# A change to a kernel

A Trainium2 kernel in raw Bass. Each change is traced through the code before it is run; then its result is given, and at the end why.

## The inputs

From the reference program:

~~~python
kernel_name = 'mk_gnn_preln_d4_gnn_r64_228c9c'
~~~

The reference program's inputs, by name, type and shape:

~~~text
x: float32 [100000, 64]
src: int32 [25000]
dst: int32 [25000]
edge_attr_64: float32 [25000, 64]
L0_gnn_memory_weights: float32 [64]
L0_gnn_gru_w_ih: float32 [192, 64]
L0_gnn_gru_w_hh: float32 [192, 64]
L0_gnn_gru_b_ih: float32 [192]
L0_gnn_gru_b_hh: float32 [192]
L0_gnn_wt_w: float32 [4096, 64]
L0_gnn_wt_b: float32 [4096]
L0_gnn_gcn_bias: float32 [64]
L1_gnn_W1: float32 [64, 128]
L1_gnn_b1: float32 [128]
L1_gnn_W2: float32 [128, 64]
L1_gnn_b2: float32 [64]
L2_gnn_W_self: float32 [64, 64]
L2_gnn_W_neigh: float32 [64, 64]
L2_gnn_bias: float32 [64]
L3_gnn_W_att: float32 [4, 64, 64]
L3_gnn_a_src: float32 [4, 64]
L3_gnn_a_dst: float32 [4, 64]
L3_gnn_W_g: float32 [64, 64]
L3_gnn_b_g: float32 [64]
L3_gnn_W_w: float32 [128, 64]
L3_gnn_b_w: float32 [64]
~~~

## The kernel

This version passes the check below. Parts that the changes do not touch are left out, as marked.

~~~python
import numpy as np
import concourse.bass as bass
from concourse import mybir
F32 = mybir.dt.float32
I32 = mybir.dt.int32
ALU = mybir.AluOpType
ACT = mybir.ActivationFunctionType
AX = mybir.AxisListType
N, E, D = 100000, 25000, 64
P = 125
T = E // P
G = 5
GC = T // G
UC = 8
GU = GC // UC
NODES = N // P
STAGES = 5
# ... lines 18 to 24 stand in the diff
SLOPE = 0.2
BIG = 1e30
NOREP = 32768
_NORM = 8
def _turn(dense=False, **edge):
    chunk = {"dl": 32, "ds": 32, "df": 1, "dr": 1, "std": 4, "o": 2 * DU, "dve": 4 * _NORM} if dense else {}
    return {k: edge.get(k, 0) + chunk.get(k, 0) for k in {**edge, **chunk}}
TURN = {
# ... lines 33 to 48 stand in the diff
    def __init__(self):
        self.n, self.g, self.per, self.start = {name: 1 for name in COUNT_FROM_ONE}, None, {}, {}
    def add(self, name, k=1):
        self.n[name] = self.n.get(name, 0) + k
        return self.value(name)
# ... lines 54 to 59 stand in the diff
        got = {k: v - self.start.get(k, 0) for k, v in self.n.items() if v != self.start.get(k, 0)}
        assert got == {k: v for k, v in self.per.items() if v}, (got, self.per)
# ... lines 62 to 68 stand in the diff
    def sem(name):
        return nc.alloc_semaphore(name)
    node_tab = nc.dram_tensor("node_tab", (N, 2), F32, kind="Internal").ap()
    xt = nc.dram_tensor("xt", (E, D), F32, kind="Internal").ap()
    gt = nc.dram_tensor("gt", (E, D), F32, kind="Internal").ap()
    xt_v = xt.rearrange("(p t) d -> p t d", p=P)
    gt_v = gt.rearrange("(p t) d -> p t d", p=P)
    ea_v = a["edge_attr_64"].rearrange("(p t) d -> p t d", p=P)
    x_v = a["x"].rearrange("(p t) d -> p t d", p=P)
    out_v = out.rearrange("(p t) d -> p t d", p=P)
    Xs = sb("Xs", [P, T, D])
    Y = sb("Y", [128, T, D])
    tmpA = sb("tmpA", [P, GC, D])
# ... lines 82 to 89 stand in the diff
    dst_i = sb("dst_i", [P, T], I32)
    rep_i = sb("rep_i", [P, T], I32)
    sct_i = sb("sct_i", [P, T], I32)
    dstf = sb("dstf", [P, T])
    nextf = sb("nextf", [P, 1])
    next_i = sb("next_i", [P, 1], I32)
    same = sb("same", [P, T])
    notlast = sb("notlast", [P, T])
    infirst = sb("infirst", [P, T])
    inopen = sb("inopen", [P, T])
    dinvd = sb("dinvd", [P, T])
    dinvs = sb("dinvs", [P, T])
    invdeg = sb("invdeg", [P, T])
    S = sb("S", [P, T, HEADS])
    Sd = sb("Sd", [P, T, HEADS])
    Tg = sb("Tg", [P, T, 2])
    W8 = sb("W8", [P, T])
# ... lines 107 to 136 left out
    bwr = sb("bwr", [1, 3, D])
    epsc = sb("epsc", [P, 1])
    BF16 = mybir.dt.bfloat16
    ones_b = sb("ones_b", [3, P], BF16)
# ... lines 141 to 147 stand in the diff
    psO = [nc.alloc_psum_tensor(f"psO{i}", [128, 512], F32) for i in range(2)]
    psZ = nc.alloc_psum_tensor("psZ", [128, 512], F32)
    psS = nc.alloc_psum_tensor("psS", [128, 512], F32)
    s_in = sem("inputs_loaded")
# ... lines 152 to 164 left out
    s_part = sem("bias_parts_split")
    s_parts = sem("bias_parts_spread")
    s_tab = sem("node_table_written")
    s_gx = sem("src_rows_gathered")
    s_gt = sem("table_rows_gathered")
    s_gd = sem("dst_rows_gathered")
    s_xs = sem("dst_rows_stored")
    s_xl = sem("dst_rows_loaded")
    s_xu = sem("dst_rows_updated")
    s_ea = sem("edge_attr_loaded")
    s_var = sem("variances_ready")
    s_std = sem("roots_ready")
    s_h = sem("h_ready")
    s_hc = sem("h_copied")
    s_tr = sem("transposed")
# ... lines 180 to 182 left out
    s_o = sem("unit_ready")
    s_ou = sem("unit_used")
    s_am = sem("head_done")
    s_zu = sem("messages_used")
    s_dl = sem("dense_loaded")
    s_df = sem("dense_input_free")
    s_dr = sem("dense_result_ready")
    s_ds = sem("dense_result_stored")
# ... lines 191 to 197 left out
    s_g1 = sem("hop_rows_stored")
    s_out = sem("rows_scattered")
    PARTS = [(0, 120), (120, P)]
# ... lines 201 to 204 left out
    loads = [
        (src_i[:, :], a["src"].rearrange("(p t) -> p t", p=P)),
        (dst_i[:, :], a["dst"].rearrange("(p t) -> p t", p=P)),
# ... lines 208 to 220 left out
    for k, name in enumerate(("L3_gnn_a_src", "L3_gnn_a_dst")):
        loads.append((aB[:, k, :, :].rearrange("p h o -> p (h o)"),
                      a[name].rearrange("(a h) o -> a (h o)", a=1).to_broadcast([128, HEADS * D])))
    for k in range(2):
# ... lines 225 to 230 left out
            (wa[h, :, :], a["L3_gnn_W_att"].rearrange("h i o -> i h o")),
            (wg[h, :], a["L3_gnn_W_g"]),
            (BW[h, W_SELF, h], a["L2_gnn_W_self"]),
            (BW[h, W_NEIGH, h], a["L2_gnn_W_neigh"]),
# ... lines 235 to 242 stand in the diff
        return t[0:P, bass.ds(g * GC + lo, n)] if len(t.shape) == 2 else t[0:P, bass.ds(g * GC + lo, n), :]
    def pairs(t, c):
        return t[0:P, c:c + 2, :].rearrange("p a b -> p (a b)")
    def unit_rows(ps):
        return ps[0:P, :].rearrange("p (c d) -> p c d", d=D)
    with nc.Block() as block:
        @block.sync
        def _(sp):
            see = Seen()
            def await_(semaphore, count):
                sp.wait_ge(semaphore, count)
                sp.nop(nofuse=True)
            def dense_load(c):
                for lo, hi in PARTS:
                    sp.dma_start(din[lo:hi, :, :], x_v[lo:hi, bass.ts(c, DC), :]).then_inc(s_dl, 16)
# ... lines 258 to 266 stand in the diff
                sp.dma_start(dst, src, allow_slow_non_contiguous=True).then_inc(s_in, 16)
            for lo, hi in PARTS:
                sp.dma_start(node_tab.rearrange("(p n) c -> p (n c)", p=P)[lo:hi, :],
                             tmpA[lo:hi, 0:25, :].rearrange("p a b -> p (a b)")).then_inc(s_ds, 16)
            sp.wait_ge(s_part, 3)
            for k in range(3):
                sp.dma_start(parts_b[k:k + 1, :, :].rearrange("p a b -> p (a b)"), part[:, k, :]).then_inc(s_parts, 16)
            sp.wait_ge(s_set, 1)
            dense_load(0)
            def chunk(c, last=False):
                await_(s_df, see.add("df"))
                if not last:
                    dense_load(c + 1)
                await_(s_dr, see.add("dr"))
                dense_store(c)
            for phase, turns in (("rows", G), ("lone", LONE), ("table", G)):
                with sp.Fori(0, turns) as g:
                    see.enter(g, {"df": 1, "dr": 1})
                    chunk(g + FIRST_CHUNK[phase])
                    see.leave(turns)
            for stage in range(STAGES):
                if stage == 1:
                    sp.wait_ge(s_st, 1)
# ... lines 290 to 315 stand in the diff
            see = Seen()
            nc.gpsimd.memset(BW[:, :, :], 0.0).then_inc(s_preset, 1)
            nc.gpsimd.memset(next_i[:, :], -1).then_inc(s_preset, 1)
            nc.gpsimd.memset(tmpA[:, :, :], 0.0).then_inc(s_preset, 1)
            nc.gpsimd.memset(ones[:, :], 1.0).then_inc(s_preset, 1)
            nc.gpsimd.memset(BV[:, :, :], 0.0).then_inc(s_preset, 1)
# ... lines 322 to 328 stand in the diff
            nc.gpsimd.affine_select(out=ident[:, :], in_=ident[:, :], compare_op=ALU.not_equal, fill=1.0,
                                    base=0, pattern=[[-1, 128]], channel_multiplier=1).then_inc(s_preset, 1)
            def cut_carry_matrices():
                pool.wait_ge(s_kraw, 3)
# ... lines 333 to 337 left out
            def gather(dst, table, rows, index, t, s):
                nc.gpsimd.indirect_dma_start(dst, None, table, bass.IndirectOffsetOnAxis(ap=index[:, t:t + 1], axis=0),
                                             bounds_check=rows - 1, oob_is_err=False).then_inc(s, 16)
            def scatter(table, rows, index, t, src, s):
                nc.gpsimd.indirect_dma_start(table, bass.IndirectOffsetOnAxis(ap=index[:, t:t + 1], axis=0), src, None,
                                             bounds_check=rows - 1, oob_is_err=False).then_inc(s, 16)
# ... lines 344 to 346 left out
            for g in range(G):
                for t in columns(g):
                    gather(Xs[:, t, :], a["x"], N, src_i, t, s_gx)
# ... lines 350 to 353 left out
            pool.wait_ge(s_ds, 32)
            for t in range(T):
                scatter(node_tab, N, sct_i, t, Tg[:, t, :], s_tab)
            pool.wait_ge(s_tab, 16 * T)
            for g in range(G):
                for t in columns(g):
# ... lines 360 to 376 stand in the diff
                            gather(Xs[:, t, :], xt, E, rep_i, t, s_gx)
                        else:
                            gather(Y[0:P, t, :], gt, E, rep_i, t, s_gx)
                    pool.wait_ge(s_gx, 16 * GC * (stage * G + g + 1))
            pool.wait_ge(s_ds, 32 * (CHUNKS + 1))
# ... lines 382 to 389 stand in the diff
            def done(ins):
                ins.then_inc(s_pe, 1)
            pe.wait_ge(s_in, NLOAD)
            pe.wait_ge(s_preset, 10)
# ... lines 394 to 411 left out
            done(nc.tensor.matmul(psS[0:P, 320:321], Kc[:, :], invdeg[:, T - 1:T], start=True, stop=True))
# ... lines 413 to 415 left out
            def transposes(src, col, bank):
                for q in range(UC // 2):
                    last = nc.tensor.transpose(psT[bank][:, q * P:(q + 1) * P], pairs(src, col + 2 * q), ident[0:P, 0:P])
                last.then_inc(s_tr, 1)
            def bias(k, r):
                nc.tensor.matmul(psO[k % 2][0:P, :], ones_b[:, :], parts_b[:, r:r + 1, :].to_broadcast([3, UC, D]),
                                 start=True, stop=False)
            def free_result(k):
                n = see.add("o") - 1
                pe.wait_ge(s_ou, n if k == 0 else n - 1)
            def lin(src, col, n, w, r):
                pe.wait_ge(s_h, see.add("h"))
                for k in range(n + 1):
                    if k < n:
                        transposes(src, col + UC * k, k % 2)
                    if k >= 1:
# ... lines 432 to 434 left out
                        pe.wait_ge(s_ht, see.add("ht"))
                        for q in range(UC // 2):
                            last = nc.tensor.matmul(psO[u % 2][0:P, 128 * q:128 * q + 128], HT[:, u % 2, q * P:(q + 1) * P],
                                                    BW[:, w, :], start=False, stop=(q == UC // 2 - 1))
                        last.then_inc(s_o, 1)
            def score(src, n, v):
                pe.wait_ge(s_h, see.add("h"))
                for k in range(n + 1):
                    if k < n:
                        transposes(src, UC * k, k % 2)
                    if k >= 1:
                        u = k - 1
                        free_result(u)
                        pe.wait_ge(s_ht, see.add("ht"))
                        for q in range(UC // 2):
                            last = nc.tensor.matmul(psO[u % 2][0:P, 8 * q:8 * q + 8], HT[:, u % 2, q * P:(q + 1) * P],
                                                    BV[:, v, :], start=True, stop=True)
                        last.then_inc(s_o, 1)
            def back(u, r):
                free_result(u)
                pe.wait_ge(s_y, see.add("y"))
                for q in range(UC // 2):
                    last = nc.tensor.matmul(psO[u % 2][0:P, 128 * q:128 * q + 128], YT[:, u % 2, q * P:(q + 1) * P],
                                            ident[:, :], is_transpose=True, start=(q == 0), stop=(r is None and q == UC // 2 - 1))
                if r is not None:
                    last = nc.tensor.matmul(psO[u % 2][0:P, :], ones_b[:, :], parts_b[:, r:r + 1, :].to_broadcast([3, UC, D]),
                                            start=False, stop=True)
                last.then_inc(s_o, 1)
            def relu_units(src, col, n, r):
                pe.wait_ge(s_h, see.add("h"))
                for k in range(n + 2):
                    if k < n:
                        transposes(src, col + UC * k, k % 2)
                    if 1 <= k <= n:
                        u = k - 1
                        pe.wait_ge(s_ht, see.add("ht"))
# ... lines 471 to 474 left out
            def neigh_units(n):
                pe.wait_ge(s_h, see.add("h"))
                for u in range(n):
# ... lines 478 to 481 left out
                    pe.wait_ge(s_ht, see.add("ht", 2))
# ... lines 483 to 486 left out
            def mlp_units(n):
                pe.wait_ge(s_hc, see.add("hc"))
                transposes(tmpA, 0, 0)
                for u in range(n):
                    if u + 1 < n:
                        transposes(tmpA, UC * (u + 1), (u + 1) % 2)
                    pe.wait_ge(s_ht, see.add("ht"))
                    for z in range(2):
                        half = slice(64 * z, 64 * z + 64)
                        last = nc.tensor.matmul(psM[z][:, 0:4 * P], W1[half, :], HT[half, u % 2, 0:4 * P], start=True, stop=True)
                    last.then_inc(s_m, 1)
# ... lines 498 to 500 left out
                    for q in range(UC // 2):
                        for z in range(2):
                            last = nc.tensor.matmul(psO[u % 2][0:P, 128 * q + 64 * z:128 * q + 64 * z + 64],
                                                    YT[:, z, q * P:(q + 1) * P], W2[:, :], start=False,
                                                    stop=(q == UC // 2 - 1 and z == 1))
                    last.then_inc(s_o, 1)
            def messages(n):
                for u in range(n):
                    src = tmpA if u % 2 == 0 else tmpB
                    pe.wait_ge(s_h, see.add("h"))
                    for k in range(HEADS + 1):
                        if k < HEADS:
                            transposes(src, UC * k, k % 2)
                        if k >= 1:
                            h = k - 1
                            if h == 0:
                                pe.wait_ge(s_zu, see.add("zu") - 1)
                            pe.wait_ge(s_ht, see.add("ht"))
                            for q in range(UC // 2):
                                last = nc.tensor.matmul(psZ[0:P, 128 * q:128 * q + 128], HT[:, h % 2, q * P:(q + 1) * P],
                                                        BW[:, W_ATT + h, :], start=(h == 0 and q == 0),
                                                       stop=(h == HEADS - 1 and q == UC // 2 - 1))
                            last.then_inc(s_am, 1)
            def carries(kinds, stage):
                for kind in kinds:
                    pe.wait_ge(s_ct, see.add("ct"))
                    if kind == "sum":
                        last = nc.tensor.matmul(psS[0:P, 0:D], Kc[:, :], Y[0:P, T - 1, :], start=True, stop=True)
                    elif kind == "messages":
                        last = nc.tensor.matmul(psS[0:P, 0:D], Kc[:, :], Xs[:, T - 1, :], start=True, stop=True)
                    elif kind == "den":
                        last = nc.tensor.matmul(psS[0:P, 0:HEADS], Kc[:, :], Sd[:, T - 1, :], start=True, stop=True)
                    elif kind == "hold":
                        last = nc.tensor.matmul(psS[0:P, 0:HEADS], Bm[:, :], Sd[:, 0, :], start=True, stop=True)
                    else:
                        last = nc.tensor.matmul(psS[0:P, 0:HEADS * P], ones[0:P, 0:P], diag[:, :, :], start=True, stop=True)
                    last.then_inc(s_cp, 1)
            def dense():
                for half in range(2):
                    lin(dh, HC * half, HU, W_L0, BROW_DENSE)
                for half in range(2):
                    relu_units(dh, HC * half, HU, BROW_END)
            pe.wait_ge(s_parts, 48)
            CHUNK = {"h": 4, "ht": 2 * DU, "o": 2 * DU, "y": DU}
            def turn(chunk, **edge):
                return {k: edge.get(k, 0) + chunk.get(k, 0) for k in {**edge, **chunk}}
            with pe.Fori(0, G) as g:
                see.enter(g, turn(CHUNK, h=1, ht=GU, o=GU))
                lin(tmpA, 0, GU, W_L0, BROW_L0)
                dense()
                see.leave(G)
            for turns in (LONE, G):
                with pe.Fori(0, turns) as g:
                    see.enter(g, CHUNK)
                    dense()
# ... lines 556 to 573 stand in the diff
                       2: {"h": 1, "ht": 2 * GU, "y": GU, "o": GU}, 3: {"h": 1, "ht": GU, "o": GU},
                       4: {"h": 1, "ht": GU, "o": GU}}[stage]
                if stage == 1:
                    see.add("hc", G)
                with pe.Fori(0, G) as g:
                    see.enter(g, per)
                    if stage == 0:
                        lin(tmpA, 0, GU, W_L0, BROW_L0)
                    elif stage == 1:
                        mlp_units(GU)
                    elif stage == 2:
                        neigh_units(GU)
                    elif stage == 3:
                        score(tmpA, GU, 1)
                    else:
                        lin(tmpA, 0, GU, W_HOP, BROW_END)
                    see.leave(G)
# ... lines 591 to 593 left out
        def _(act):
# ... lines 595 to 604 left out
            nc.scalar.activation(dinvd[:, :], dinvd[:, :], ACT.Sqrt).then_inc(s_act, 1)
            act.wait_ge(s_pe, 14)
            def evac(bank):
                act.wait_ge(s_tr, see.add("tr"))
                nc.scalar.activation(HT[:, bank, 0:4 * P], psT[bank][:, 0:4 * P], ACT.Copy).then_inc(s_ht, 1)
            def free_transposed(k):
                n = see.add("o") - 1
                act.wait_ge(s_o, n if k == 0 else n - 1)
# ... lines 613 to 634 left out
            def mlp_units(n):
                for k in range(n + 1):
# ... lines 637 to 639 left out
                    if k >= 1:
                        act.wait_ge(s_m, see.add("m"))
                        o = see.value("o") - (2 if k < n else 1)
                        act.wait_ge(s_o, o)
                        for z in range(2):
                            last = nc.scalar.activation(YT[:, z, 0:4 * P], psM[z][:, 0:4 * P], ACT.Relu, bias=b1c[:, 0:1])
                        last.then_inc(s_y, 1)
            def messages(n):
                for u in range(n):
                    for h in range(HEADS):
                        m = see.add("am") - 1
                        if u == 0 and h == 0:
                            act.wait_ge(s_o, see.value("o"))
                        act.wait_ge(s_am, m if h == 0 else m - 1)
                        evac(h % 2)
            def roots(n):
                act.wait_ge(s_var, see.add("var"))
                nc.scalar.activation(sm[:, 5, 0:n], sm[:, 2, 0:n], ACT.Sqrt, bias=epsc[:, 0:1], scale=1.0 / D).then_inc(s_std, 1)
            def copy_h(dst, src):
                nc.scalar.activation(dst, src, ACT.Copy).then_inc(s_hc, 1)
            def dense(first=True):
                if first:
                    roots(HC)
                    roots(HC)
                see.add("h", 4)
                lin(HU)
                lin(HU)
                roots(HC)
                roots(HC)
                relu_units(HU)
                relu_units(HU)
            CHUNK = {"h": 4, "tr": 2 * DU, "o": 2 * DU, "m": DU, "var": 4}
            def turn(chunk, **edge):
                return {k: edge.get(k, 0) + chunk.get(k, 0) for k in {**edge, **chunk}}
            with act.Fori(0, G) as g:
                see.enter(g, turn(CHUNK, h=1, tr=GU, o=GU, var=1))
                roots(GC)
                act.wait_ge(s_h, see.add("h"))
                copy_h(cols(Y, g), tmpA[:, :, :])
                roots(HC)
                roots(HC)
                lin(GU)
                dense(False)
                see.leave(G)
            with act.Fori(0, LONE) as g:
                see.enter(g, CHUNK)
                dense()
                see.leave(LONE)
            with act.Fori(0, G) as g:
                see.enter(g, turn(CHUNK, gt=16 * GC))
                act.wait_ge(s_gt, see.add("gt", 16 * GC))
                nc.scalar.activation(cols(dinvs, g), Tg[:, bass.ts(g, GC), 1], ACT.Sqrt, bias=ones[0:P, 0:1]).then_inc(s_std, 1)
                dense()
# ... lines 693 to 716 stand in the diff
                       4: {"h": 1, "tr": GU, "o": GU}}[stage]
                if stage == 1:
                    act.wait_ge(s_sum, 2)
                with act.Fori(0, G) as g:
                    see.enter(g, per)
                    if stage in (0, 2, 3):
                        roots(GC)
                    if stage == 1:
                        act.wait_ge(s_tr, see.value("tr"))
                        copy_h(tmpA[:, :, :], cols(Y, g))
# ... lines 727 to 733 left out
                    see.leave(G)
# ... lines 735 to 738 left out
        def _(dve):
# ... lines 740 to 746 left out
            def step(ins):
                chain(ins)
                settle()
            marks = {"gate": (0, s_gate), "set": (1, s_set), "df": (2, s_df), "dr": (3, s_dr), "ct": (4, s_ct),
                     "sum": (5, s_sum), "xu": (6, s_xu), "st": (7, s_st), "fix": (8, s_fix)}
            see.add("gate", 2)
            def mark(name):
                k, semaphore = marks[name]
                n = see.add(name)
                if not isinstance(n, int) or n > 1:
                    dve.wait_ge(semaphore, n - 1)
                v.memset(mcol[:, k:k + 1], 0.0).then_inc(semaphore, 1)
            dve.wait_ge(s_in, NLOAD)
            dve.wait_ge(s_preset, 10)
            step(v.tensor_tensor(gru[:, 0:3, :], gru[:, 0:3, :], gru[:, 3:4, :].to_broadcast([64, 3, D]), ALU.mult))
            step(v.tensor_reduce(gsm[:, 6:9], gru[:, 0:3, :], AX.X, ALU.add))
            step(v.tensor_tensor(gsm[:, 6:9], gsm[:, 6:9], gsm[:, 0:3], ALU.add))
            v.tensor_tensor(gsm[:, 9:11], gsm[:, 6:8], gsm[:, 3:5], ALU.add).then_inc(s_gate, 1)
            dve.wait_ge(s_act, 1)
            step(v.tensor_tensor(gsm[:, 11:12], gsm[:, 9:10], gsm[:, 5:6], ALU.mult))
# ... lines 767 to 769 left out
            step(v.tensor_scalar(gsm[:, 10:11], gsm[:, 10:11], -1.0, 1.0, ALU.mult, ALU.add))
            step(v.tensor_tensor(gsm[:, 11:12], gsm[:, 11:12], gsm[:, 10:11], ALU.mult))
            v.tensor_scalar(diag[0:64, 0, 0:64], ident[0:64, 0:64], gsm[:, 11:12], None, ALU.mult).then_inc(s_um, 1)
            chain(v.tensor_copy(dstf[:, :], dst_i[:, :]))
# ... lines 774 to 778 left out
            v.tensor_scalar(diag[:, 2, :], ident[0:P, 0:P], dstf[:, T - 1:T], None, ALU.mult).then_inc(s_ids, 1)
            chain(v.tensor_tensor(same[:, 1:T], dstf[:, 1:T], dstf[:, 0:T - 1], ALU.is_equal))
# ... lines 781 to 789 left out
            v.tensor_scalar(Kc[:, :], psS[0:P, 64:64 + P], dstf[:, T - 1:T], None, ALU.is_equal).then_inc(s_kraw, 1)
# ... lines 791 to 804 left out
            v.scalar_tensor_tensor(sct_i[:, :], notlast[:, :], float(2 * N), dstf[:, :], ALU.mult, ALU.add).then_inc(s_pay, 1)
# ... lines 806 to 849 left out
            def norm_relu(x, dst, n, scale=None, signal=None):
                for j in range(n):
                    last = v.bn_stats(st[:, j, :], x(j))
                step(last)
                k = sm[:, :, 0:n]
                chain(v.tensor_tensor(k[:, 0, :], st[:, 0:n, 1], st[:, 0:n, 4], ALU.add))
                chain(v.tensor_tensor(k[:, 1, :], st[:, 0:n, 1], st[:, 0:n, 4], ALU.subtract))
                chain(v.tensor_tensor(k[:, 2, :], st[:, 0:n, 2], st[:, 0:n, 5], ALU.add))
                settle()
                chain(v.tensor_scalar(k[:, 4, :], k[:, 0, :], 0.5, None, ALU.mult))
                chain(v.scalar_tensor_tensor(k[:, 3, :], k[:, 1, :], D / 4.0, k[:, 1, :], ALU.mult, ALU.mult))
                settle()
                v.tensor_tensor(k[:, 2, :], k[:, 2, :], k[:, 3, :], ALU.add).then_inc(s_var, 1)
                chain(v.tensor_tensor(dst, x(None), wide(k[:, 4, :], n), ALU.subtract))
                dve.wait_ge(s_std, see.add("std"))
                step(v.reciprocal(k[:, 5, :], k[:, 5, :]))
                if scale is not None:
                    step(v.tensor_tensor(k[:, 5, :], k[:, 5, :], scale, ALU.mult))
                ins = v.scalar_tensor_tensor(dst, dst, 0.0, wide(k[:, 5, :], n), ALU.max, ALU.mult)
                if signal is None:
                    step(ins)
                else:
                    ins.then_inc(signal, 1)
            def group_cols(t, g):
                return lambda j: cols(t, g) if j is None else t[0:P, g * GC + j, :]
            def buffer_cols(t):
                return lambda j: t[:, :, :] if j is None else t[:, j, :]
            def add_units(at, n, base=None, free=None):
                for k in range(n):
                    dve.wait_ge(s_o, see.add("o"))
                    v.tensor_tensor(at(k), (base or at)(k), unit_rows(psO[k % 2]), ALU.add).then_inc(s_ou, 1)
                dve.wait_ge(s_ou, see.value("o"))
# ... lines 882 to 889 left out
            def dense_rest():
                dve.wait_ge(s_ds, see.add("ds", 32))
                for z in range(2):
                    add_units(half_units(dout, z), HU, base=half_units(din, z))
                    if z == 1:
                        mark("df")
                    norm_relu(half(dout, z), half(dh, z)(None), HC, signal=s_h)
                for z in range(2):
                    add_units(half_units(dout, z), HU)
                mark("dr")
# ... lines 900 to 928 left out
            def softmax():
# ... lines 930 to 936 left out
                for h in range(HEADS):
                    chain(v.tensor_scalar(diag[:, h, :], ident[0:P, 0:P], Sd[:, T - 1, h:h + 1], None, ALU.mult))
# ... lines 939 to 942 left out
                step(v.tensor_tensor(diag[:, :, :], tails, KP[:, :].unsqueeze(1).to_broadcast([P, HEADS, P]), ALU.add))
# ... lines 944 to 958 left out
                step(v.tensor_scalar(Sd[:, :, :], Sd[:, :, :], 1e-16, None, ALU.max))
                step(v.reciprocal(Sd[:, :, :], Sd[:, :, :]))
                step(v.tensor_tensor(S[:, :, :], S[:, :, :], Sd[:, :, :], ALU.mult))
            def weighted(g, u):
                dst = (tmpA if u % 2 == 0 else tmpB)[:, 0:HEADS * UC, :].rearrange("p (h c) d -> p h c d", h=HEADS)
                for h in range(HEADS):
                    last = v.tensor_tensor(dst[:, h, :, :], cols(Xs, g, UC * u, UC),
                                           S[:, bass.ds(g * GC + UC * u, UC), h:h + 1].to_broadcast([P, UC, D]), ALU.mult)
                last.then_inc(s_h, 1)
            def take_messages(g, u):
                dve.wait_ge(s_am, see.add("am", HEADS))
                v.tensor_scalar(cols(Xs, g, UC * u, UC), unit_rows(psZ), 1.0, None, ALU.mult).then_inc(s_zu, 1)
            def src_norm(stage, g):
                dve.wait_ge(s_gx, see.add("gx", 16 * GC))
                rows = group_cols(Xs, g)
                if stage == 1:
                    norm_relu(rows, tmpA[:, :, :], GC)
                    chain(v.tensor_tensor(cols(Xs, g), cols(Xs, g), c1b[:, :].unsqueeze(1).to_broadcast([P, GC, D]), ALU.add))
                    step(v.tensor_tensor(cols(Y, g), cols(Y, g), tmpA[:, :, :], ALU.add))
                else:
                    dve.wait_ge(s_hc, see.add("hc") - 1)
                    norm_relu(rows, tmpA[:, :, :], GC, signal=s_h)
            def src_units(g):
                add_units(lambda k: cols(Xs, g, UC * k, UC), GU)
            def table_rows(g):
                dve.wait_ge(s_gt, see.add("gt", 16 * GC))
                chain(v.tensor_scalar(cols(rep_i, g), Tg[:, bass.ts(g, GC), 0], float(NOREP), None, ALU.add))
                dve.wait_ge(s_std, see.add("std"))
                step(v.reciprocal(cols(dinvs, g), cols(dinvs, g)))
                chain(v.tensor_tensor(cols(Y, g), cols(Y, g), wide(cols(dinvs, g), GC), ALU.mult))
# ... lines 989 to 993 left out
                        take_messages(g, u - 1)
            def take_scores(dst, g):
                for k in range(GU):
                    dve.wait_ge(s_o, see.add("o"))
# ... lines 998 to 1011 stand in the diff
                elif stage == 1:
# ... lines 1013 to 1027 stand in the diff
            with dve.Fori(0, G) as g:
                see.enter(g, TURN["rows"])
                src_norm(0, g)
                dense_first()
                src_units(g)
                dense_rest()
                see.leave(G)
            with dve.Fori(0, LONE) as g:
                see.enter(g, TURN["lone"])
                dense_first()
                dense_rest()
                see.leave(LONE)
            dve.wait_ge(s_hc, see.value("hc"))
            with dve.Fori(0, G) as g:
                see.enter(g, TURN["table"])
                table_rows(g)
                dense_first()
                dense_rest()
                see.leave(G)
            for stage in range(STAGES):
# ... lines 1048 to 1068 stand in the diff
                settle()
                if stage == 4:
                    dve.wait_ge(s_gx, 16 * T * 5)
                    dve.wait_ge(s_zu, GU * G + 1)
                scan_sums(Y, Xs if stage == 3 else Y)
                carry_sums(Y)
                if stage == 4:
                    scan_sums(Xs, Xs)
                    carry_sums(Xs)
# ... lines 1078 to 1087 stand in the diff
                if stage == 3:
                    softmax()
_INS = ['x', 'src', 'dst', 'edge_attr_64', 'L0_gnn_memory_weights', 'L0_gnn_gru_w_ih', 'L0_gnn_gru_b_ih',
        'L0_gnn_gru_b_hh', 'L0_gnn_wt_w', 'L0_gnn_wt_b', 'L0_gnn_gcn_bias', 'L1_gnn_W1', 'L1_gnn_b1', 'L1_gnn_W2',
        'L1_gnn_b2', 'L2_gnn_W_self', 'L2_gnn_W_neigh', 'L2_gnn_bias', 'L3_gnn_W_att', 'L3_gnn_a_src', 'L3_gnn_a_dst',
        'L3_gnn_W_g', 'L3_gnn_b_g', 'L3_gnn_W_w', 'L3_gnn_b_w']
def kernel(**inputs):
# ... lines 1095 to 1102 left out
    out = nc.dram_tensor("out_0", (N, D), F32, kind="ExternalOutput").ap()
    gnn_kernel(nc, args, out)
    return _run(nc, [arrays], core_ids=[0]).results[0]["out_0"]
~~~

## The check

Each version is built for the chip and then run in the instruction-level simulator with its race detector on. The run must end, and the outputs must be finite and agree with the reference within bounds. A version can fail by a data race, a semaphore race, a deadlock, NaN or inf, wrong values, a read of memory that it has not written, or a refusal by the build. The simulator fills memory that was never written with NaN and refuses most reads of bytes that still belong to an earlier tile. The race detector takes semaphore waits and drains, with what follows from them, as order. Queue order serves between TensorE's matmuls and transposes, except in the row-tile case below; on another engine it does not order a compute instruction's write after an earlier compute instruction's read, whatever the distance. It also counts as data races, when nothing orders them, two engines on one PSUM bank and 32-partition quadrant, reads included; two matmuls from different row tiles of one tiling mode into one bank and quadrant; and two Pool instructions in which different Q7 cores both read or both write the same 16 partitions, the cores being counted from each operand's start partition. A wait on an engine's compute instruction covers its earlier compute instructions. Most reads of SBUF or PSUM bytes last written under another tensor's name are refused, padding included.

## Change 1, to the kernel above

~~~diff
--- before.py
+++ after.py
@@ -18,7 +18,8 @@
 DC = 32
 DU = DC // UC
 HC, HU = DC // 2, DU // 2
-LONE = 10
+LONE = 5
+DENSE_STAGES = (1, 3)
 HEADS = 4
 HID = 2 * D
 EPS = 1e-5
@@ -33,16 +34,16 @@
     "rows": _turn(True, gx=16 * GC, hc=1, std=1, o=GU, dve=_NORM),
     "lone": _turn(True),
     "table": _turn(True, gt=16 * GC, std=1, dve=3),
-    1: _turn(True, gx=16 * GC, std=1, dve=_NORM + 3),
-    2: _turn(gx=16 * GC, hc=1, std=1, o=GU, dve=_NORM),
-    3: _turn(gx=16 * GC, hc=1, std=1, o=GU, dve=_NORM),
+    1: _turn(1 in DENSE_STAGES, gx=16 * GC, std=1, dve=_NORM + 3),
+    2: _turn(2 in DENSE_STAGES, gx=16 * GC, hc=1, std=1, o=GU, dve=_NORM),
+    3: _turn(3 in DENSE_STAGES, gx=16 * GC, hc=1, std=1, o=GU, dve=_NORM),
     4: _turn(am=HEADS * GU),
 }
 DST_TURN = [
     {"gd": 16 * GC, "xu": 1, "o": GU, "dve": _NORM + 3, "std": 1},
     {"xl": 32, "xu": 1, "o": GU},
     {"xl": 32, "xu": 1, "o": GU, "dve": _NORM + 1, "std": 1},
-    {"xl": 32, "xu": 1, "o": GU, "dve": _NORM + 1, "std": 1},
+    {"xl": 32, "xu": 1, "o": GU, "dve": _NORM + 1, "std": 1, "g1": 32},
     {"xl": 32, "xu": 1, "o": GU, "dve": 1},
 ]
 class Seen:
@@ -54,6 +55,13 @@
     def value(self, name):
         v = self.n.get(name, 0)
         return v if self.g is None else self.g * self.per.get(name, 0) + v
+    def by_pairs(self, engine, per, body):
+        with engine.Fori(0, G // 2) as k:
+            self.enter(k, {name: 2 * v for name, v in per.items()})
+            body(k * 2, 0)
+            body(k * 2 + 1, 1)
+            self.leave(G // 2)
+        body(G - 1, 0)
     def enter(self, g, per):
         self.g, self.per, self.start = g, per, dict(self.n)
     def leave(self, turns):
@@ -62,7 +70,7 @@
         for k, v in got.items():
             self.n[k] += v * (turns - 1)
         self.g, self.per = None, {}
-COUNT_FROM_ONE = ("o", "zu", "am", "hc", "df", "dr", "xu")
+COUNT_FROM_ONE = ("o", "zu", "am", "hc", "df", "dr", "xu", "g1")
 def gnn_kernel(nc, a, out):
     def sb(name, shape, dt=F32):
         return nc.alloc_sbuf_tensor(name, shape, dt)
@@ -82,8 +90,10 @@
     tmpB = sb("tmpB", [P, GC, D])
     xdg = sb("xdg", [P, GC, D])
     din = sb("din", [P, DC, D])
-    dout = sb("dout", [P, DC, D])
-    dh = sb("dh", [P, DC, D])
+    dbuf = sb("dbuf", [P, 2 * DC, D])
+    dout = dbuf[:, 0:DC, :]
+    dh = dbuf[:, DC:2 * DC, :]
+    xd = [xdg, dbuf[:, 0:GC, :]]
     HT = sb("HT", [128, 2, 512])
     YT = sb("YT", [128, 2, 512])
     src_i = sb("src_i", [P, T], I32)
@@ -141,7 +151,7 @@
     parts_b = sb("parts_b", [3, 4, D], BF16)
     part = sb("part", [1, 3, 4 * D], BF16)
     rest = sb("rest", [1, 4 * D])
-    bcol = sb("bcol", [P, 8])
+    bcol = sb("bcol", [P, 9])
     mcol = sb("mcol", [P, 16])
     psT = [nc.alloc_psum_tensor(f"psT{i}", [128, 512], F32) for i in range(2)]
     psM = [nc.alloc_psum_tensor(f"psM{i}", [128, 512], F32) for i in range(2)]
@@ -235,8 +245,11 @@
         ]
     NLOAD = 16 * len(loads)
     CHUNKS = NODES // DC
-    FIRST_CHUNK = {"rows": 0, "lone": G, "table": G + LONE, 1: 2 * G + LONE}
-    assert 3 * G + LONE == CHUNKS
+    FIRST_CHUNK = {"rows": 0, "lone": G, "table": G + LONE,
+                   **{stage: (2 + i) * G + LONE for i, stage in enumerate(DENSE_STAGES)}}
+    assert (2 + len(DENSE_STAGES)) * G + LONE == CHUNKS
+    def chunks_before(stage):
+        return 2 * G + LONE + G * sum(s <= stage for s in DENSE_STAGES)
     CARRY = {0: ["sum"], 1: ["sum"], 2: ["sum"], 3: ["sum"], 4: ["sum", "messages"]}
     SOFTMAX = ["hold", "max", "hold", "den", "hold"]
     def cols(t, g, lo=0, n=GC):
@@ -258,9 +271,12 @@
             def dense_store(c):
                 for lo, hi in PARTS:
                     sp.dma_start(out_v[lo:hi, bass.ts(c, DC), :], dout[lo:hi, :, :]).then_inc(s_ds, 16)
-            def x_store(g):
+            def x_load(g, b):
                 for lo, hi in PARTS:
-                    sp.dma_start(xt_v[lo:hi, bass.ts(g, GC), :], xdg[lo:hi, :, :]).then_inc(s_xs, 16)
+                    sp.dma_start(xd[b][lo:hi, :, :], xt_v[lo:hi, bass.ts(g, GC), :]).then_inc(s_xl, 16)
+            def x_store(g, b):
+                for lo, hi in PARTS:
+                    sp.dma_start(xt_v[lo:hi, bass.ts(g, GC), :], xd[b][lo:hi, :, :]).then_inc(s_xs, 16)
                 await_(s_xs, see.add("xs", 32))
             sp.wait_ge(s_preset, 3)
             for dst, src in loads:
@@ -290,26 +306,29 @@
                     for g in range(G):
                         for lo, hi in PARTS:
                             sp.dma_start(Y[lo:hi, g * GC:(g + 1) * GC, :], ea_v[lo:hi, g * GC:(g + 1) * GC, :]).then_inc(s_ea, 16)
-                    with sp.Fori(0, G - 1) as g:
+                if stage in DENSE_STAGES:
+                    end = stage == DENSE_STAGES[-1]
+                    with sp.Fori(0, G - end) as g:
                         see.enter(g, {"df": 1, "dr": 1})
-                        chunk(g + FIRST_CHUNK[1])
-                        see.leave(G - 1)
-                    chunk(CHUNKS - 1, last=True)
-                with sp.Fori(0, G) as g:
-                    see.enter(g, {"xu": 1, **({"xs": 32} if stage < 3 else {"g1": 32} if stage == 3 else {"out": 16 * GC})})
-                    if stage > 0:
-                        for lo, hi in PARTS:
-                            sp.dma_start(xdg[lo:hi, :, :], xt_v[lo:hi, bass.ts(g, GC), :]).then_inc(s_xl, 16)
+                        chunk(g + FIRST_CHUNK[stage])
+                        see.leave(G - end)
+                    if end:
+                        chunk(CHUNKS - 1, last=True)
+                def dst_rows(g, b):
+                    if stage > 0 and not (isinstance(g, int) and g == G - 1):
+                        x_load(g + 1, 1 - b)
                     await_(s_xu, see.add("xu"))
                     if stage < 3:
-                        x_store(g)
+                        x_store(g, b)
                     elif stage == 3:
                         for lo, hi in PARTS:
                             sp.dma_start(gt_v[lo:hi, bass.ts(g, GC), :], tmpB[lo:hi, :, :]).then_inc(s_g1, 16)
-                        await_(s_g1, see.add("g1", 32))
                     else:
                         await_(s_out, see.add("out", 16 * GC))
-                    see.leave(G)
+                if stage > 0:
+                    await_(s_ds, 32 * (1 + chunks_before(stage)))
+                    x_load(0, 0)
+                see.by_pairs(sp, {"xu": 1, **({"xs": 32} if stage < 3 else {} if stage == 3 else {"out": 16 * GC})}, dst_rows)
             sp.wait_ge(s_ds, 32 * (CHUNKS + 1))
         @block.gpsimd
         def _(pool):
@@ -322,7 +341,7 @@
             nc.gpsimd.memset(ones_b[:, :], 1.0).then_inc(s_preset, 1)
             nc.gpsimd.iota(rep_i[:, :], pattern=[[1, T]], base=-NOREP, channel_multiplier=T).then_inc(s_preset, 1)
             nc.gpsimd.memset(epsc[:, :], EPS).then_inc(s_preset, 1)
-            for k, semaphore in enumerate((s_o, s_ou, s_zu, s_am, s_hc, s_df, s_dr, s_xu)):
+            for k, semaphore in enumerate((s_o, s_ou, s_zu, s_am, s_hc, s_df, s_dr, s_xu, s_g1)):
                 nc.gpsimd.memset(bcol[:, k:k + 1], 0.0).then_inc(semaphore, 1)
             nc.gpsimd.memset(ident[:, :], 0.0).then_inc(s_preset, 1)
             pool.wait_ge(s_preset, 9)
@@ -360,17 +379,19 @@
                     gather(Tg[:, t, :], node_tab, N, src_i, t, s_gt)
                 pool.wait_ge(s_gt, 16 * GC * (g + 1))
             for g in range(G):
-                if g > 0:
-                    pool.wait_ge(s_xs, 32 * g)
+                if g == 1:
+                    pool.wait_ge(s_ds, 32 * (1 + chunks_before(0)))
+                if g > 1:
+                    pool.wait_ge(s_xs, 32 * (g - 1))
                 for t in columns(g):
-                    gather(xdg[:, t - g * GC, :], a["x"], N, dst_i, t, s_gd)
+                    gather(xd[g % 2][:, t - g * GC, :], a["x"], N, dst_i, t, s_gd)
                 pool.wait_ge(s_gd, 16 * GC * (g + 1))
             for stage in range(1, STAGES):
                 pool.wait_ge(s_st, stage)
                 if stage < 4:
                     pool.wait_ge(s_xs, 32 * G * stage)
                 else:
-                    pool.wait_ge(s_g1, 32 * G)
+                    pool.wait_ge(s_g1, 32 * G + 1)
                 for g in range(G):
                     for t in columns(g):
                         if stage < 4:
@@ -382,8 +403,8 @@
             for g in range(G):
                 pool.wait_ge(s_xu, 4 * G + g + 2)
                 for t in columns(g):
-                    scatter(out, N, sct_i, t, xdg[:, t - g * GC, :], s_out)
-            pool.wait_ge(s_out, 16 * T)
+                    scatter(out, N, sct_i, t, xd[g % 2][:, t - g * GC, :], s_out)
+                pool.wait_ge(s_out, 16 * GC * (g + 1))
         @block.tensor
         def _(pe):
             see = Seen()
@@ -556,18 +577,18 @@
                     see.leave(turns)
             for stage in range(STAGES):
                 if stage > 0:
-                    per = {1: CHUNK, 2: {"h": 1, "ht": GU, "o": GU, "y": GU}, 3: {"h": 1, "ht": GU, "o": GU},
+                    per = {1: {}, 2: {"h": 1, "ht": GU, "o": GU, "y": GU}, 3: {"h": 1, "ht": GU, "o": GU},
                            4: {"h": GU, "ht": HEADS * GU, "zu": GU}}[stage]
                     with pe.Fori(0, G) as g:
-                        see.enter(g, per)
-                        if stage == 1:
-                            dense()
-                        elif stage == 2:
+                        see.enter(g, turn(CHUNK if stage in DENSE_STAGES else {}, **per))
+                        if stage == 2:
                             relu_units(tmpA, 0, GU, None)
                         elif stage == 3:
                             score(tmpA, GU, 0)
                         elif stage == 4:
                             messages(GU)
+                        if stage in DENSE_STAGES:
+                            dense()
                         see.leave(G)
                 carries(CARRY[stage], stage)
                 per = {0: {"h": 1, "ht": GU, "o": GU}, 1: {"hc": 1, "ht": GU, "y": GU, "o": GU},
@@ -693,24 +714,27 @@
                 see.leave(G)
             for stage in range(STAGES):
                 if stage > 0:
-                    per = {1: turn(CHUNK, var=1), 2: {"var": 1, "h": 1, "tr": GU, "o": GU, "m": GU},
+                    per = {1: {"var": 1}, 2: {"var": 1, "h": 1, "tr": GU, "o": GU, "m": GU},
                            3: {"var": 1, "h": 1, "tr": GU, "o": GU}, 4: {"h": GU, "tr": HEADS * GU, "am": HEADS * GU}}[stage]
                     with act.Fori(0, G) as g:
-                        see.enter(g, per)
+                        see.enter(g, turn(CHUNK if stage in DENSE_STAGES else {}, **per))
                         if stage < 4:
                             roots(GC)
                         if stage in (2, 3):
                             act.wait_ge(s_h, see.add("h"))
                             copy_h(cols(Xs if stage == 3 else Y, g), tmpA[:, :, :])
-                        if stage == 1:
-                            dense()
-                        elif stage == 2:
+                        if stage in DENSE_STAGES:
+                            roots(HC)
+                            roots(HC)
+                        if stage == 2:
                             relu_units(GU)
                         elif stage == 3:
                             lin(GU)
-                        else:
+                        elif stage == 4:
                             see.add("h", GU)
                             messages(GU)
+                        if stage in DENSE_STAGES:
+                            dense(False)
                         see.leave(G)
                 per = {0: {"h": 1, "tr": GU, "o": GU, "var": 1}, 1: {"tr": GU, "m": GU, "o": GU},
                        2: {"h": 1, "tr": 2 * GU, "m": GU, "o": GU, "var": 1}, 3: {"h": 1, "tr": GU, "o": GU, "var": 1},
@@ -998,14 +1022,14 @@
                     v.tensor_scalar(cols(dst, g, UC * k, UC), psO[k % 2][0:P, 0:UC * HEADS].rearrange("p (c h) -> p c h", h=HEADS),
                                     1.0, None, ALU.mult).then_inc(s_ou, 1)
                 dve.wait_ge(s_ou, see.value("o"))
-            def dst_work(stage, g):
-                at = lambda k: xdg[:, UC * k:UC * k + UC, :]
+            def dst_work(stage, g, rows):
+                at = lambda k: rows[:, UC * k:UC * k + UC, :]
                 if stage == 0:
                     dve.wait_ge(s_gd, see.add("gd", 16 * GC))
                 else:
                     dve.wait_ge(s_xl, see.add("xl", 32))
                 if stage == 0:
-                    norm_relu(buffer_cols(xdg), tmpA[:, :, :], GC, scale=cols(dinvd, g))
+                    norm_relu(buffer_cols(rows), tmpA[:, :, :], GC, scale=cols(dinvd, g))
                     step(v.tensor_tensor(tmpA[:, :, :], tmpA[:, :, :], cols(Y, g), ALU.add))
                     v.tensor_tensor(tmpA[:, :, :], tmpA[:, :, :], wide(cols(dinvd, g), GC), ALU.mult).then_inc(s_h, 1)
                     add_units(at, GU)
@@ -1013,15 +1037,16 @@
                     add_units(at, GU)
                 elif stage == 2:
                     chain(v.tensor_tensor(tmpB[:, :, :], cols(Y, g), wide(cols(invdeg, g), GC), ALU.mult))
-                    norm_relu(buffer_cols(xdg), tmpA[:, :, :], GC, signal=s_h)
+                    norm_relu(buffer_cols(rows), tmpA[:, :, :], GC, signal=s_h)
                     add_units(at, GU)
                 elif stage == 3:
-                    norm_relu(buffer_cols(xdg), tmpA[:, :, :], GC, signal=s_h)
+                    norm_relu(buffer_cols(rows), tmpA[:, :, :], GC, signal=s_h)
+                    dve.wait_ge(s_g1, see.add("g1", 32) - 32)
                     chain(v.tensor_tensor(tmpB[:, :, :], cols(Y, g), wide(cols(invdeg, g), GC), ALU.mult))
                     take_scores(Sd, g)
                 else:
                     v.tensor_tensor(tmpA[:, :, :], cols(Y, g), wide(cols(invdeg, g), GC), ALU.mult).then_inc(s_h, 1)
-                    step(v.tensor_tensor(xdg[:, :, :], xdg[:, :, :], cols(Xs, g), ALU.add))
+                    step(v.tensor_tensor(rows[:, :, :], rows[:, :, :], cols(Xs, g), ALU.add))
                     add_units(at, GU)
                 mark("xu")
             dve.wait_ge(s_ds, 32)
@@ -1048,21 +1073,24 @@
                 if stage == 1:
                     dve.wait_ge(s_ea, 32 * G)
                 if stage == 4:
-                    dve.wait_ge(s_g1, 32 * G)
+                    dve.wait_ge(s_g1, 32 * G + 1)
+                if stage in DENSE_STAGES:
+                    dve.wait_ge(s_xs, 32 * G * min(stage, 3))
                 if stage > 0:
                     with dve.Fori(0, G) as g:
                         see.enter(g, TURN[stage])
                         if stage < 4:
                             src_norm(stage, g)
-                        if stage == 1:
+                        if stage in DENSE_STAGES:
                             dense_first()
-                            dense_rest()
-                        elif stage == 2:
+                        if stage == 2:
                             src_units(g)
                         elif stage == 3:
                             take_scores(S, g)
                         elif stage == 4:
                             all_messages(g)
+                        if stage in DENSE_STAGES:
+                            dense_rest()
                         see.leave(G)
                 if stage in (0, 2, 3):
                     dve.wait_ge(s_hc, see.value("hc"))
@@ -1078,10 +1106,7 @@
                 mark("sum")
                 if stage == 1:
                     see.add("hc", G)
-                with dve.Fori(0, G) as g:
-                    see.enter(g, DST_TURN[stage])
-                    dst_work(stage, g)
-                    see.leave(G)
+                see.by_pairs(dve, DST_TURN[stage], lambda g, b: dst_work(stage, g, xd[b]))
                 if stage == 3:
                     step(v.memset(Y[:, :, :], 0.0))
                 mark("st")
~~~

### Trace

1. Hunks in order.
- Constants: `LONE = 5`, `DENSE_STAGES = (1, 3)`.
- `TURN`: stage 3 also takes a dense chunk; `DST_TURN[3]` gains `"g1": 32`.
- `Seen.by_pairs`: two bodies per loop trip and a tail.
- `COUNT_FROM_ONE` gains `g1`.
- Buffers: `dbuf` of 64 columns holds `dout` and `dh`; `xd[1]` is `dbuf[:, 0:40]`.
- `bcol` grows to 9 columns.
- Chunk numbering: `FIRST_CHUNK`, `chunks_before`.
- SP: `x_load`, `x_store(g, b)`, dense chunks in stages 1 and 3, `dst_rows` that prefetches; semaphores `s_xl`, `s_xs`, `s_ds`, `s_g1`.
- Pool: a ninth seeding memset, stage 0 gathers into `xd[g % 2]`, scatters from it, `s_g1` wait plus one.
- PE and ACT: dense work moved after the stage work, in stages 1 and 3, except ACT's first two `roots(HC)`, which stand before it.
- DVE: `rows` parameter, `s_g1` wait in stage 3, `s_xs` wait before dense stages, `by_pairs`.

2. Chunk numbering. N/P = 800 and DC = 32 give CHUNKS = 25. The new assertion is (2+2)*5+5 = 25. First chunks are rows 0, lone 5, table 10, stage 1 15, stage 3 20. Stage 1 runs `G - end` = 5 trips, the last loading chunk 20; stage 3 runs 4 trips and then chunk 24 without a further load. Each chunk is loaded and stored once.

3. Counting in `by_pairs`. With G = 5 the loop has k = 0, 1, giving g = 0, 1, 2, 3 with b = 0, 1, 0, 1, and the tail is g = 4, b = 0. `enter` doubles the per-trip counts, and `value` gives k*2*per plus the local offset, so the second body is one `per` ahead. `leave(2)` adds one more doubled trip, and the tail adds one `per`. Five turns are counted. The `isinstance(g, int) and g == G - 1` test suppresses the prefetch only in the tail, so g = 3 loads g = 4 into `xd[0]`. The indices hold.

4. Does `xd[1]` collide with dense work in stage 0? Pool writes it first at g = 1, after `pool.wait_ge(s_ds, 32 * (1 + chunks_before(0)))`, which is 32*16 = 512: the node table and chunks 0 to 14. The store of chunk 14 follows `await_(s_dr, ...)`, and `mark("dr")` follows `add_units`, which waits on `s_o` after the last PE read of `dh`. That closes the overlap with both `dout` and the first 8 columns of `dh`. For g = 2, 3, 4 the waits are 32, 64, 96 on `s_xs`, the stores of g = 0, 1, 2 that last used the same buffer. SP awaits each store before the next one, so these counts are unambiguous.

5. Does dense work in stages 1 and 3 overwrite stored rows too early? `dve.wait_ge(s_xs, 32 * G * min(stage, 3))` is 160 for stage 1 and 480 for stage 3, exactly the stores of stage 0 and of stages 0 to 2. In the other direction, SP waits for `s_ds` 32*21 = 672 in stage 1 and 32*26 = 832 in stage 3 before any `x_load`. Reuse of `dbuf` in both directions is ordered.

6. Stage 3 with `s_g1`. The seed memset makes it 1. DVE waits for 1, 33, 65, 97, 129 before writing `tmpB` at g = 0 to 4. The store of turn g is issued only after `xu` of that turn, so at each wait only the previous turn's two DMAs can supply the missing 32. Pool and DVE later wait for 161. All five values are exact.

7. Stage 3's new dense order. DVE: `src_norm`, `dense_first`, `take_scores`, `dense_rest`. PE: `score`, then `dense()`. ACT: `roots(GC)`, `copy_h`, two `roots(HC)`, `lin(GU)`, `dense(False)`. This matches the "rows" shape: h = 1+4, o = GU + 2*DU. `free_result(0)` waits until every earlier unit is used before bank reuse. No cycle appears in the printed lines; the bodies of `dense_first` and the ACT `lin` are left out.

8. Now the prefetch and `s_xl`. In stage 1 SP runs `x_load(0, 0)`, two DMAs each `.then_inc(s_xl, 16)`, and then enters `dst_rows(0, 0)`, whose first act is `x_load(g + 1, 1 - b)`, two more DMAs on the same `s_xl`. Only after these four comes `await_(s_xu, ...)`. Does any SP line wait for load 0 before load 1 is issued? The lines between are only the loop entry and the `stage > 0` test. No printed line on SP awaits `s_xl` at all.

9. The consumer. `dst_work(1, 0, xdg)` runs `dve.wait_ge(s_xl, see.add("xl", 32))`, which is wait for 32. At that time 64 increments may be arriving: 32 from rows 0 into `xdg` and 32 from rows 1 into `dbuf`. The count 32 can be reached by, say, 20 from load 0 and 12 from load 1. The Trainium skill's DMA page says exactly this: two DMAs in flight sharing one semaphore let a wait pass before the earlier one has landed, because the later one's early engine completions fill the count. It also says completion is not FIFO per issuing engine, so issue order on SP does not help. With 120- and 5-partition pieces, the pieces use different numbers of engines (15 and 5), and on this queue the sequencer writes the remaining 16 - k increments at once, so load 1 contributes early without any data.

10. Could another wait order it? DVE reaches `dst_work` after the carries and `s_hc`-type waits of stage 1; none covers load 0. Middle trip: at g = 1 SP has awaited `s_xs` for turn 0 and issues load 2 into `xdg` without a wait on `s_xl` for load 1; DVE waits for 64, which loads 1 and 2 can both supply. At g = 4 only load 4 remains and the wait for 160 is exact. So turns 0 to 3 of stages 1 to 4 are ambiguous. The former code issued one load per turn, after the previous turn's `xu`, so its wait was exact.

11. Remaining places. The stage 4 scatter waits `16 * GC * (g + 1)` per turn, so `s_out` stays exact, and SP awaits it before the buffer is reloaded. The space change is one column in `bcol`, and `dbuf` equals the two old buffers. The new slices are ordinary access patterns of one tensor name, written before they are read.

12. Weighing. The double buffering of rows, the `dbuf` overlap and `s_g1` are all ordered. The fault is the shared `s_xl` with two loads in flight: DVE's wait for 32 in stage 1 can be met by different increments. The unordered read of `xdg` is its consequence, so a data race is the rival label; the ambiguous wait is met at the wait itself, before the read. The forecast is a semaphore race on `s_xl`, first in stage 1, turn 0.

Verdict before the run: it fails with a semaphore race (chance of passing: 5 in 100).

### Result

The version failed with a semaphore race.

~~~text
SemaphoreRace: DVE (I-14083) waits for semaphore $121 dst_rows_loaded >= 32, which can be met by SP (I-328) (incremented it to 16), SP (I-329) (incremented it to 32) and also by SP (I-345) (incremented it to 48), SP (I-350) (incremented it to 64): on hardware the wait may pass after either.
~~~

## Trying a fix

Steps 8 to 10 found it: DVE's wait `dst_rows_loaded >= 32` counts SP's I-328 and I-329, the two pieces of `x_load(0, 0)`, but I-345 and I-350, the pieces of the prefetch, can meet it too. SP must see load g landed before issuing load g + 1.

~~~diff
--- before.py
+++ after.py
@@ -316,4 +316,6 @@
                         chunk(CHUNKS - 1, last=True)
                 def dst_rows(g, b):
+                    if stage > 0:
+                        await_(s_xl, see.add("xl", 32))
                     if stage > 0 and not (isinstance(g, int) and g == G - 1):
                         x_load(g + 1, 1 - b)
@@ -329,5 +331,6 @@
                     await_(s_ds, 32 * (1 + chunks_before(stage)))
                     x_load(0, 0)
-                see.by_pairs(sp, {"xu": 1, **({"xs": 32} if stage < 3 else {} if stage == 3 else {"out": 16 * GC})}, dst_rows)
+                see.by_pairs(sp, {"xu": 1, "xl": 32 if stage > 0 else 0,
+                                  **({"xs": 32} if stage < 3 else {} if stage == 3 else {"out": 16 * GC})}, dst_rows)
             sp.wait_ge(s_ds, 32 * (CHUNKS + 1))
         @block.gpsimd
~~~

SP now waits for 32 more on `s_xl` each turn, so every prefetch increment is ordered after those that DVE's wait counts. The load of g + 1 is still issued before `xu` of g. The per-turn count matches `leave`, with zero dropped in stage 0, and the tail adds its own 32. No wait cycle appears, since a load needs nothing from DVE. A second hidden fault, perhaps in stage 3's new dense order, is the main risk. Chance of passing: 82 in 100.

The patched version passed the check.

The pass confirms that ordering load g + 1 after load g removes the ambiguous wait, and the per-turn counts close. It was not run on a chip. The patch cures the fault, and gives up only having two row loads in flight. Two phrases of the forecast go too far: the load is issued before SP's `await_(s_xu, ...)`, not surely before `xu` of g, and it follows DVE's `xu` of g - 1, without a wait cycle.

## Why change 1 failed

The rule is the Trainium skill's DMA page: when two DMAs in flight share a semaphore, a wait for the earlier one's count alone can pass before its data has landed, seen on trn2 as stale partitions. The two pieces of one load may share it, because the wait counts the full increments of both. The kernel before the change had the same single semaphore, but each load was issued after the previous turn's `s_xu`, so each count had one meaning. On a chip DVE could work on old `xdg` rows and give wrong values.

The trace in hindsight. The forecast of the trace was right, and steps 8 and 9 decided it. Step 10 has a slip: it speaks of `s_hc`-type waits of stage 1, while DVE's printed `s_hc` waits skip stage 1 (`if stage in (0, 2, 3)`, and the `else` branch of `src_norm`); that no other printed wait covers load 0 still holds. The recounted values hold: 25 chunks, 512, 672 and 832 on `s_ds`, 160 and 480 on `s_xs`, 161 on `s_g1`, and 15 and 5 engines for pieces of 120 and 5 partitions. The result settles the label doubt in step 12: the checker stopped at the wait. It shows only the stage 1 case; step 10's later turns were not shown failing. Step 7 noted that `dense_first` and ACT's `lin` are left out; the patched version, which keeps that order, passed.

To carry over. When a load is moved ahead of the wait that used to separate it from the next one, check whether its completion semaphore is shared: give each buffer its own semaphore, or wait for the earlier load before issuing the next, or issue the next only after the consumer's wait, as the kernel before the change did. Then recount the per-trip increments.
